# Transformer layer: windowed grouped-query attention with distance bias, then gated feed-forward

A Trainium2 kernel in raw Bass, and a series of changes to it. Each change is traced through the code, then its result is given.

Five engine queues run in parallel and are ordered only by semaphores whose waits name absolute counts. A first stage normalises `x`, projects it and stores q, k and v in DRAM scratch. The second stage runs 16 groups `n` of 32 units `u`: scores in `bank[u % 2]`, `add_bias` and `exps` through four-slot rings, `transpose_p` into `bank[2 + u % 2]`, a split into `pT_hi` and `pT_lo`, and per tile of four units a Pool `finish_o` into one of two `o_out` slots that the sync engine stores. From group 5 on, the output projection of tile t = n − 5 is spread over the units by `STEP`, and `finish_tile` adds the residual. The last stage runs the feed-forward over 11 chunks per batch, with a single `hid` buffer.

## The inputs

The reference program's inputs, by name, type and shape:

~~~text
L0_attn_x: float32 [4, 512, 512]
L0_attn_wq: float32 [2048, 512]
L0_attn_wk: float32 [512, 512]
L0_attn_wv: float32 [512, 512]
L0_attn_wo: float32 [512, 2048]
L0_attn_q_norm_w: float32 [2048]
L0_attn_k_norm_w: float32 [512]
L0_ffn_gate_w: float32 [1408, 512]
L0_ffn_up_w: float32 [1408, 512]
L0_ffn_down_w: float32 [512, 1408]
L0_ffn_gate_s: float32 [1408]
L0_ffn_up_s: float32 [1408]
L0_ffn_down_s: float32 [512]
~~~

## The kernel

This version passes the check below. Parts that the changes do not touch are left out, as marked.

~~~python
from contextlib import ExitStack
import concourse.bass as bass
import numpy as np
from concourse import mybir
F32 = mybir.dt.float32
F32R = mybir.dt.float32r
F16 = mybir.dt.float16
ACT = mybir.ActivationFunctionType
ALU = mybir.AluOpType
P = 128
B, T, D = 4, 512, 512
H, G, HD = 32, 8, 64
REP = H // G
WINDOW = 256
INTER = 1408
KC = D // P
TT = T // P
QC, KVC = H * HD // P, G * HD // P
WQKV = (H + 2 * G) * HD
NB = WINDOW // P + 1
WIN = NB * P
IC = INTER // P
RMS_EPS, LN_EPS = 1e-6, 1e-5
BIG = 1e30
VSCALE = 1024.0
NGEMM = QC + KVC + TT
NSQ = QC + KVC - 2
WBLOCKS = WQKV // T
UNITS = 2 * TT * REP
LAG = TT + 1
STEP = 7
RING = 4
PIECE = 3
DMA = 16
RATIO = 2.0 ** (-8.0 / H)
TINY = 1e-30
CONSTANTS = 6
def projection_schedule():
    k0, q = QC, iter(range(QC))
    order = [("gemm", n) for n in range(k0 + 2)] + [("root", 0)]
    for n, count in zip(range(k0 + 2, NGEMM), (3, 3, 3, 3, 2, 2)):
        order += [("norm", next(q)) for _ in range(count)] + [("gemm", n)]
        if n == k0 + KVC + 1:
            order.append(("root", 1))
    return order + [("norm", f) for f in range(QC, QC + KVC)]
def feed_forward_pieces():
    return [(kind, c, min(PIECE, IC - c)) for c in range(0, IC, PIECE) for kind in ("gate", "up", "down")]
SCHEDULE = projection_schedule()
PIECES = feed_forward_pieces()
def attention_loops(eng, attend):
    attend(0)
    with eng.Fori(1, LAG) as n:
        attend(n)
    attend(LAG, 0)
    with eng.Fori(1, TT) as i:
        attend(LAG + i, i)
    with eng.Fori(0, TT) as i:
        attend(LAG + TT + i, TT + i)
    with eng.Fori(0, TT - 1) as i:
        attend(LAG + 2 * TT + i, 2 * TT + i)
def at_least(eng, sem, value):
    if isinstance(value, int) and value <= 0:
        return
    eng.wait_ge(sem, value)
def part_products(a_hi, a_lo, b_hi, b_lo):
    return ((a_hi, b_hi), (a_lo, b_hi), (a_hi, b_lo))
def window(i):
    first = max(0, i - NB + 1)
    return first, i - first + 1, (first - i + NB - 1) * P
def qk_stores(b, f):
    per_q, per_k = 2 * DMA, 4 * DMA
    in_batch = per_q * (f // 2) if f < QC else per_q * (QC // 2) + per_k * ((f - QC) // 2)
    return (per_q * (QC // 2) + per_k * (KVC // 2)) * b + in_batch
def sandwich_layer(nc, x, wqT, wkT, wvT, woT, q_norm, k_norm, gateT, upT, downT, gate_s, up_s, down_s, out):
# ... lines 75 to 77 left out
    q_scr = nc.dram_tensor("q_scr", [B * H, HD, 2, T], F32, kind="Internal").ap()
    k_scr = nc.dram_tensor("k_scr", [B * G, HD, 2, 2, T], F32, kind="Internal").ap()
    v_scr = nc.dram_tensor("v_scr", [B * G, P, TT, 2 * HD], F16, kind="Internal").ap()
    o_scr = nc.dram_tensor("o_scr", [B * TT, TT, P, 2 * REP * HD], F32, kind="Internal").ap()
    vn_scr = nc.dram_tensor("vn_scr", [P, G * HD], F32, kind="Internal").ap()
    z_scr = nc.dram_tensor("z_scr", [B * TT, P, D], F32, kind="Internal").ap()
    with ExitStack() as ctx:
        def sb(scope, name, shape, dt=F32):
            return scope.enter_context(nc.sbuf_tensor(name, shape, dt))
        def sem(name):
            return ctx.enter_context(nc.semaphore(name))
        def sems(names):
            return [sem(name) for name in names.split()]
        bank = [ctx.enter_context(nc.psum_tensor(f"bank{i}", [P, 512], F32)) for i in range(8)]
# ... lines 92 to 113 left out
            qk_lo = sb(s1, "qk_lo", [P, 2, T], F32R)
            v_out = sb(s1, "v_out", [P, G, 2, HD], F16)
            qn_raw = sb(s1, "qn_raw", [P, QC])
            norm_w = sb(s1, "norm_w", [P, QC + KVC])
        with ExitStack() as s2:
            wo_hi = sb(s2, "wo_hi", [P, QC, D], F32R)
            wo_lo = sb(s2, "wo_lo", [P, QC, D], F32R)
            wo_stage = sb(s2, "wo_stage", [P, 2, D])
            q_st = sb(s2, "q_st", [P, 2, REP, T], F32R)
            k_st = sb(s2, "k_st", [P, 2, 2, T], F32R)
            v_st = sb(s2, "v_st", [P, 2, TT, 2 * HD], F16)
            dist = sb(s2, "dist", [P, WIN])
            slopes = sb(s2, "slopes", [P, H + 4 * REP])
            v_norm = sb(s2, "v_norm", [P, G + 2, HD])
            bias = sb(s2, "bias", [P, 2, REP, WIN])
            u_sb = sb(s2, "u_sb", [P, RING, WIN])
            low = sb(s2, "low", [P, RING])
            p_sb = sb(s2, "p_sb", [P, RING, WIN])
            pT_hi = sb(s2, "pT_hi", [P, RING, WIN], F16)
            pT_lo = sb(s2, "pT_lo", [P, RING, WIN], F16)
            p_sum = sb(s2, "p_sum", [P, TT, REP])
            inv_sum = sb(s2, "inv_sum", [P, 2, REP])
            o_low = sb(s2, "o_low", [P, REP, HD])
            o_raw = sb(s2, "o_raw", [P, 2, REP, HD])
            o_mid = sb(s2, "o_mid", [P, REP, HD])
            o_out = sb(s2, "o_out", [P, 2, REP, HD])
            o_in = sb(s2, "o_in", [P, TT, 2 * REP * HD])
            oT_hi = sb(s2, "oT_hi", [P, 2, 4, P], F32R)
            oT_lo = sb(s2, "oT_lo", [P, 2, 4, P], F32R)
            x_res = sb(s2, "x_res", [P, D])
            y_n = sb(s2, "y_n", [P, D])
            z_out = sb(s2, "z_out", [P, D])
        with ExitStack() as s4:
            gu_hi = sb(s4, "gu_hi", [P, KC, 2, INTER], F32R)
            gu_lo = sb(s4, "gu_lo", [P, KC, 2, INTER], F32R)
            dn_hi = sb(s4, "dn_hi", [P, IC, D], F32R)
            dn_lo = sb(s4, "dn_lo", [P, IC, D], F32R)
            f_stage = sb(s4, "f_stage", [P, 2, KC * PIECE * P])
            zT_hi = sb(s4, "zT_hi", [P, KC, T], F32R)
# ... lines 153 to 159 left out
            z_res = sb(s4, "z_res", [P, TT, D])
            gate_sc = sb(s4, "gate_sc", [P, IC])
            up_sc = sb(s4, "up_sc", [P, IC])
            down_sc = sb(s4, "down_sc", [P, D])
        const_ready, x_loaded, norm_loaded, norm_ready, vn_stored = sems(
# ... lines 165 to 175 left out
        held = sem("held")
        heads_loaded, o_stored, wo_loaded = sems("heads_loaded0 heads_loaded1"), sems("o_stored0 o_stored1"), sems("wo_loaded0 wo_loaded1")
        dist_ready, bias_ready, vn_loaded = sems("dist_ready bias_ready vn_loaded")
        s_psum, u_ready, p_ready, pT_psum, pT_hi_ready, pT_ready, pv_done = sems(
            "s_psum u_ready p_ready pT_psum pT_hi_ready pT_ready pv_done")
        inv_sum_ready, o_low_ready, o_raw_ready, o_mid_ready, o_ready = sems(
            "inv_sum_ready o_low_ready o_raw_ready o_mid_ready o_ready")
        wo_hi_ready, wo_ready, tile_loaded, res1_loaded, oT_psum, oT_hi_ready, oT_ready, oT_used = sems(
            "wo_hi_ready wo_ready tile_loaded res1_loaded oT_psum oT_hi_ready oT_ready oT_used")
        y_stats, y_moments, y_var, y_rstd, y_normed, z_ready, z_stored = sems(
            "y_stats y_moments y_var y_rstd y_normed z_ready z_stored")
        f_loaded = sems("f_loaded0 f_loaded1")
        f_hi_ready, f_ready, scales_loaded, z_loaded, z_stats, z_moments, z_var, z_rstd, z_normed = sems(
            "f_hi_ready f_ready scales_loaded z_loaded z_stats z_moments z_var z_rstd z_normed")
        zT_psum, zT_hi_ready, zT_ready, gu_psum, silu_ready, hid_ready, h_hi_ready, h_ready = sems(
            "zT_psum zT_hi_ready zT_ready gu_psum silu_ready hid_ready h_hi_ready h_ready")
        down_done, ys_ready, f_stats, f_moments, f_var, f_rstd, f_normed, f_sum, res_loaded, out_stored = sems(
            "down_done ys_ready f_stats f_moments f_var f_rstd f_normed f_sum res_loaded out_stored")
        def piece(j):
            kind, at, size = PIECES[j]
            if kind == "down":
                src = f_stage[:, j % 2, 0:size * D].rearrange("p (c d) -> p c d", c=size)
                return src, dn_hi[:, at:at + size], dn_lo[:, at:at + size]
            src = f_stage[:, j % 2, 0:KC * P * size].rearrange("p (k n) -> p k n", k=KC)
            g = ("gate", "up").index(kind)
            return (src, *(w[:, :, g, P * at:P * (at + size)] for w in (gu_hi, gu_lo)))
        block = ctx.enter_context(nc.Block())
        def hold(eng):
            eng.sem_inc(held, 1)
        @block.sync
        def _(sp):
            w_src = [wqT[:, T * j:T * j + T] for j in range(H * HD // T)] + [wkT, wvT]
            def load_weights(j):
                at_least(sp, w_ready, j - 1)
                sp.dma_start(w_stage[:, j % 2], w_src[j].rearrange("(k p) n -> p k n", p=P)).then_inc(w_loaded[j % 2], DMA)
# ... lines 211 to 216 left out
            def project(b, last=False):
                if not last:
                    sp.wait_ge(xT_psum, KC * b + KC)
                    sp.dma_start(x_in[:], x_t[bass.ds(b + 1, 1)].rearrange("a p i d -> p (a i) d")).then_inc(x_loaded, DMA)
                for kind, n in SCHEDULE:
                    if kind == "gemm" and n == QC and isinstance(b, int) and b == 0:
                        sp.wait_ge(v_norm_ready, 1)
                        sp.dma_start(vn_scr, raw[:, QC + KVC - 1]).then_inc(vn_stored, DMA)
# ... lines 225 to 242 left out
            def stage1_stored(eng):
                for s in range(2):
                    eng.wait_ge(qk_stored[s], qk_stores(B, 0))
                eng.wait_ge(v_stored, DMA * B * TT)
                eng.wait_ge(vn_stored, DMA)
            stage1_stored(sp)
            def load_heads(n, s):
                at_least(sp, pv_done, UNITS * (n - 1) + UNITS // 2 * (s + 1))
                g = 2 * n + s
                sp.dma_start(k_st[:, s].bitcast(F32),
                             k_scr[bass.ds(g, 1)].rearrange("a d c t n -> (a d c) t n")).then_inc(heads_loaded[s], DMA)
                sp.dma_start(q_st[:, s].bitcast(F32),
                             q_scr[bass.ds(g * REP, REP)].rearrange("h d t n -> (d t) h n")).then_inc(heads_loaded[s], DMA)
                sp.dma_start(v_st[:, s],
                             v_scr[bass.ds(g, 1)].rearrange("a p i n -> (a p) i n")).then_inc(heads_loaded[s], DMA)
            def store_o(n, s, tiles):
                for i in tiles:
                    sp.wait_ge(o_ready, 2 * TT * n + TT * s + i + 1)
                    sp.dma_start(o_scr[bass.ds(n, 1), i, :, s * REP * HD:(s + 1) * REP * HD].rearrange("a p c -> (a p) c"),
                                 o_out[:, i % 2].rearrange("p r d -> p (r d)")).then_inc(o_stored[i % 2], DMA)
            def load_o(b, i):
                at_least(sp, oT_psum, 4 * (TT * b + i))
                sp.dma_start(o_in[:], o_scr[bass.ds(b * TT, TT), bass.ds(i, 1)].rearrange("g a p c -> p (g a) c")).then_inc(tile_loaded, DMA)
            def load_residual(t):
                at_least(sp, z_ready, t)
                sp.dma_start(x_res[:], x_flat[bass.ds(t, 1)].rearrange("a p d -> (a p) d")).then_inc(res1_loaded, DMA)
            def store_z(t):
                sp.wait_ge(z_ready, t + 1)
                sp.dma_start(z_scr[bass.ds(t, 1)].rearrange("a p d -> (a p) d"), z_out[:]).then_inc(z_stored, DMA)
            def attend(n, tile=None):
                load_heads(n, 0)
                if tile is not None:
                    for k in range(2):
                        sp.wait_ge(o_stored[k], DMA * (4 * (n - 1) + 2 - k))
                    hold(sp)
                    load_o(*tile)
                store_o(n - 1, 0, [TT - 1])
                store_o(n - 1, 1, range(TT - 1))
                load_heads(n, 1)
                if tile is not None:
                    t = TT * tile[0] + tile[1]
                    if not isinstance(t, int):
                        store_z(t - 1)
                    load_residual(t)
                store_o(n - 1, 1, [TT - 1])
                store_o(n, 0, range(TT - 1))
            load_heads(0, 0)
            load_heads(0, 1)
            sp.dma_start(v_norm[:, 0:G].rearrange("p g d -> p (g d)"), vn_scr).then_inc(vn_loaded, DMA)
            sp.dma_start(v_norm[:, G:G + 2].rearrange("p g d -> p (g d)"), vn_scr[:, 0:2 * HD]).then_inc(vn_loaded, DMA)
            for i in range(TT):
                for c in range(QC // TT * i, QC // TT * (i + 1)):
                    at_least(sp, wo_ready, c - 1)
                    sp.dma_start(wo_stage[:, c % 2], woT[P * c:P * c + P, :]).then_inc(wo_loaded[c % 2], DMA)
                if i < TT - 1:
                    store_o(0, 0, [i])
            with sp.Fori(1, LAG) as n:
                attend(n)
            attend(LAG, (0, 0))
            with sp.Fori(1, TT) as i:
                attend(LAG + i, (0, i))
            with sp.Fori(0, TT) as i:
                attend(LAG + TT + i, (1, i))
            with sp.Fori(0, TT - 1) as i:
                attend(LAG + 2 * TT + i, (2, i))
            store_o(B * TT - 1, 0, [TT - 1])
            store_o(B * TT - 1, 1, range(TT))
            for k in range(2):
                sp.wait_ge(o_stored[k], DMA * 4 * B * TT)
# ... lines 312 to 320 left out
            def load_z(tile, m, done):
                sp.dma_start(tile[:], z_scr[bass.ds(TT * m, TT)].rearrange("i p d -> p i d")).then_inc(done, DMA)
# ... lines 323 to 335 left out
            def feed_forward(m, last=False):
                if not last:
                    sp.wait_ge(zT_psum, KC * m + KC)
                    load_z(z_in, m + 1, z_loaded)
                at_least(sp, f_sum, TT * m)
                load_z(z_res, m, res_loaded)
                sp.wait_ge(f_sum, TT * m + TT)
                sp.dma_start(out_t[bass.ds(m, 1)].rearrange("a p i d -> p (a i) d"), y_s[:]).then_inc(out_stored, DMA)
# ... lines 344 to 349 left out
        def _(pool):
# ... lines 351 to 357 left out
                                    pattern=[[-1, P]], channel_multiplier=1).then_inc(const_ready, 1)
            def inverse_root(count, var_ready, value, done):
                pool.wait_ge(var_ready, value)
                nc.gpsimd.tensor_tensor(out=rstd[:, 0:count], in0=var_eps[:, 0:count], in1=minus_half[:, 0:count],
                                        op=ALU.pow).then_inc(done, 1)
            with pool.Fori(0, B) as b:
                inverse_root(TT, ln_var, b + 1, ln_rstd)
            for s in range(2):
                pool.wait_ge(qk_stored[s], qk_stores(B, 0))
            pool.wait_ge(v_stored, DMA * B * TT)
            nc.gpsimd.iota(dist[:], pattern=[[-1, WIN]], base=WINDOW, channel_multiplier=1,
                           allow_small_or_imprecise_dtypes=True).then_inc(dist_ready, 1)
            for h in range(H + 4 * REP):
                nc.gpsimd.memset(slopes[:, h:h + 1], float(np.float32(RATIO ** (h % H)))).then_inc(dist_ready, 1)
            pool.wait_ge(dist_ready, 1 + H + 4 * REP)
            nc.gpsimd.affine_select(out=dist[:], in_=dist[:], compare_op=ALU.is_ge, fill=BIG, base=WINDOW,
                                    pattern=[[-1, WIN]], channel_multiplier=1).then_inc(dist_ready, 1)
            pool.wait_ge(dist_ready, 2 + H + 4 * REP)
            nc.gpsimd.affine_select(out=dist[:], in_=dist[:], compare_op=ALU.is_ge, fill=BIG, base=0,
                                    pattern=[[1, WIN]], channel_multiplier=-1).then_inc(dist_ready, 1)
            pool.wait_ge(dist_ready, 3 + H + 4 * REP)
            def make_bias(n, q, s):
                at_least(pool, u_ready, UNITS * (n - 1) + UNITS // 2 * (s + 1))
                hold(pool)
                nc.gpsimd.tensor_tensor(out=bias[:, s], in0=dist[:].unsqueeze(1).broadcast_to([P, REP, WIN]),
                                        in1=slopes[:, bass.ds(2 * REP * q + REP * s, REP)].unsqueeze(2).broadcast_to([P, REP, WIN]),
                                        op=ALU.mult).then_inc(bias_ready, 1)
            def finish_o(n, q, s, i):
                a = 2 * TT * n + TT * s + i
                pool.wait_ge(inv_sum_ready, a + 1)
                pool.wait_ge(o_raw_ready, a + 1)
                at_least(pool, o_ready, a)
                nc.gpsimd.tensor_tensor(out=o_mid[:], in0=o_raw[:, i % 2],
                                        in1=inv_sum[:, i % 2].unsqueeze(2).broadcast_to([P, REP, HD]),
                                        op=ALU.mult).then_inc(o_mid_ready, 1)
                pool.wait_ge(o_mid_ready, a + 1)
                at_least(pool, o_stored[i % 2], DMA * (TT * n + TT // 2 * s + i // 2))
                hold(pool)
                nc.gpsimd.tensor_tensor(out=o_out[:, i % 2], in0=o_mid[:],
                                        in1=v_norm[:, bass.ds(2 * q + s, 1)].broadcast_to([P, REP, HD]),
                                        op=ALU.mult).then_inc(o_ready, 1)
            def split_wo(c):
                pool.wait_ge(wo_loaded[c % 2], DMA * (c // 2 + 1))
                nc.gpsimd.tensor_copy(wo_hi[:, c], wo_stage[:, c % 2]).then_inc(wo_hi_ready, 1)
                pool.wait_ge(wo_hi_ready, c + 1)
                nc.gpsimd.tensor_tensor(out=wo_lo[:, c], in0=wo_stage[:, c % 2], in1=wo_hi[:, c].bitcast(F32),
                                        op=ALU.subtract).then_inc(wo_ready, 1)
            def finish_tile(t):
                inverse_root(1, y_var, t + 1, y_rstd)
                pool.wait_ge(y_normed, t + 1)
                pool.wait_ge(res1_loaded, DMA * (t + 1))
                at_least(pool, z_stored, DMA * t)
                nc.gpsimd.tensor_tensor(out=z_out[:], in0=y_n[:], in1=x_res[:], op=ALU.add).then_inc(z_ready, 1)
            def attend(n, q, tile=None):
                for i in range(TT // 2, TT):
                    finish_o(n - 1, q - 1, 1, i)
                make_bias(n, q, 1)
                for i in range(TT):
                    finish_o(n, q, 0, i)
                make_bias(n + 1, q + 1, 0)
                for i in range(TT // 2):
                    finish_o(n, q, 1, i)
                if tile is not None:
                    finish_tile(tile)
            make_bias(0, 0, 0)
            make_bias(0, 0, 1)
            pool.wait_ge(vn_loaded, 2 * DMA)
            for i in range(TT):
                for c in range(QC // TT * i, QC // TT * (i + 1)):
                    split_wo(c)
                finish_o(0, 0, 0, i)
            make_bias(1, 1, 0)
            for i in range(TT // 2):
                finish_o(0, 0, 1, i)
            with pool.Fori(1, LAG) as n:
                attend(n, n)
            attend(LAG, 1, 0)
            with pool.Fori(1, TT) as i:
                attend(LAG + i, i + 1, i)
            with pool.Fori(0, TT) as i:
                attend(LAG + TT + i, i + 1, TT + i)
            with pool.Fori(0, TT - 1) as i:
                attend(LAG + 2 * TT + i, i + 1, 2 * TT + i)
            for i in range(TT // 2, TT):
                finish_o(B * TT - 1, TT - 1, 1, i)
            with pool.Fori(B * TT - LAG, B * TT) as t:
                finish_tile(t)
            inverse_root(TT, z_var, 1, z_rstd)
            def feed_forward(m, last=False):
                if not last:
                    inverse_root(TT, z_var, m + 2, z_rstd)
                inverse_root(TT, f_var, m + 1, f_rstd)
                pool.wait_ge(res_loaded, DMA * (m + 1))
                for i in range(TT):
                    pool.wait_ge(f_normed, TT * m + i + 1)
                    nc.gpsimd.tensor_tensor(out=y_s[:, i], in0=y_s[:, i], in1=z_res[:, i], op=ALU.add).then_inc(f_sum, 1)
# ... lines 454 to 457 left out
        def _(act):
            act.wait_ge(const_ready, CONSTANTS)
            nc.scalar.activation(warm[:], ones[:, 0:1], ACT.Sqrt)
            def round_xT(b):
                for kc in range(KC):
                    act.wait_ge(xT_psum, KC * b + kc + 1)
                    nc.scalar.activation(xT_hi[:, kc], bank[4 + kc % 2][:], ACT.Copy).then_inc(xT_hi_ready, 1)
            def norm_of_v():
                act.wait_ge(w_loaded[1], DMA * WBLOCKS // 2)
                for kc in range(KC):
                    nc.scalar.activation(raw[:, QC + kc], w_stage[:, 1, kc], ACT.Square).then_inc(v_squared, 1)
                act.wait_ge(v_norm_psum, 1)
                nc.scalar.activation(raw[:, QC + KVC - 1], bank[7][:], ACT.Sqrt, scale=VSCALE ** -2,
                                     bias=eps_tiny[:]).then_inc(v_norm_ready, 1)
            def project(b, last=False):
                first = isinstance(b, int) and b == 0
                for kind, n in SCHEDULE:
                    if kind == "norm":
# ... lines 476 to 501 left out
                    elif kind == "gemm":
# ... lines 503 to 505 left out
                        nc.scalar.activation(v_out[:, :, 0], bank[n % 4][:].rearrange("p (g d) -> p g d", g=G),
                                             ACT.Copy).then_inc(v_hi_ready, 1)
                if not last:
                    round_xT(b + 1)
            round_xT(0)
# ... lines 511 to 514 left out
            nc.scalar.activation(warm[:], ones[:, 0:1], ACT.Exp)
            def exps(n, u):
                A, i, r = UNITS * n + u, u // REP % TT, u % REP
                a, w = 2 * TT * n + u // REP, P * window(i)[1]
                act.wait_ge(u_ready, A + 1)
                at_least(act, pT_psum, A - RING + 1)
                if r == 0:
                    at_least(act, inv_sum_ready, a - TT + 1)
                nc.scalar.activation(p_sb[:, u % RING, 0:w], u_sb[:, u % RING, 0:w], ACT.Exp, scale=-1.0,
                                     bias=low[:, u % RING:u % RING + 1],
                                     accum_out=p_sum[:, i, r:r + 1]).then_inc(p_ready, 1)
            def round_pT(n, u):
                A, w = UNITS * n + u, P * window(u // REP % TT)[1]
                act.wait_ge(pT_psum, A + 1)
                at_least(act, pv_done, A - RING + 1)
                nc.scalar.activation(pT_hi[:, u % RING, 0:w], bank[2 + u % 2][:, 0:w], ACT.Copy).then_inc(pT_hi_ready, 1)
            def copy_low(n, u):
                act.wait_ge(pv_done, UNITS * n + u + 1)
                at_least(act, o_raw_ready, 2 * TT * n + u // REP)
                nc.scalar.activation(o_low[:], bank[4 + u // REP % 2][:].rearrange("p (r t d) -> p r t d", r=REP, t=2)[:, :, 1],
                                     ACT.Copy).then_inc(o_low_ready, 1)
            def round_oT(t, m):
                act.wait_ge(oT_psum, 4 * t + m + 1)
                at_least(act, oT_used, 4 * t + m - 1)
                nc.scalar.activation(oT_hi[:, m % 2].rearrange("p c n -> p (c n)"), bank[6][:], ACT.Copy).then_inc(oT_hi_ready, 1)
            def attend(n, tile=None):
                for u in range(UNITS):
                    exps(n, u)
                    for lag, work in ((2, round_pT), (5, copy_low)):
                        nn, uu = (n, u - lag) if u >= lag else (n - 1, UNITS + u - lag)
                        if not (isinstance(nn, int) and nn < 0) and (work is round_pT or uu % REP == REP - 1):
                            work(nn, uu)
                    if tile is not None and u % STEP == 2 and u // STEP < 4:
                        round_oT(tile, u // STEP)
            attention_loops(act, attend)
            round_pT(B * TT - 1, UNITS - 2)
            copy_low(B * TT - 1, UNITS - 1 - REP)
            round_pT(B * TT - 1, UNITS - 1)
            copy_low(B * TT - 1, UNITS - 1)
            with act.Fori(B * TT - LAG, B * TT) as t:
                for m in range(4):
                    round_oT(t, m)
            nc.scalar.activation(warm[:], ones[:, 0:1], ACT.Silu)
            def round_zT(m):
                for kc in range(KC):
                    act.wait_ge(zT_psum, KC * m + kc + 1)
                    nc.scalar.activation(zT_hi[:, kc], bank[kc][:], ACT.Copy).then_inc(zT_hi_ready, 1)
            def feed_forward(m, last=False):
                for c in range(IC):
                    C = IC * m + c
                    if isinstance(m, int) and m == 0 and c % PIECE == 0:
                        for j in range(c, c + 3):
                            kind, at, size = PIECES[j]
                            act.wait_ge(f_loaded[j % 2], DMA * (j // 2 + 1))
                            src, hi, _ = piece(j)
                            nc.scalar.activation(hi, src, ACT.Copy).then_inc(f_hi_ready, 1)
                    if isinstance(m, int) and m == 0 and c == 0:
                        act.wait_ge(scales_loaded, 3 * DMA)
                    act.wait_ge(gu_psum, 2 * C + 1)
# ... lines 574 to 577 left out
                    nc.scalar.activation(h_hi[:, c % 2], hid[:], ACT.Copy).then_inc(h_hi_ready, 1)
                if not last:
                    round_zT(m + 1)
            round_zT(0)
# ... lines 582 to 586 left out
        def _(dve):
# ... lines 588 to 598 left out
            def layer_norm(k, dst, src, i, rstd_ready, normed):
                dve.wait_ge(rstd_ready, k + 1)
                nc.vector.tensor_scalar(dst, src, moments[:, i, 0:1], rstd[:, i:i + 1], ALU.subtract, ALU.mult).then_inc(normed, 1)
            def stats_x(b):
                layer_stats(b, x_loaded, DMA * (b + 1), [x_in[:, i] for i in range(TT)], ln_stats, ln_moments, ln_var)
            def norm_x(b):
                for i in range(TT):
                    layer_norm(b, x_in[:, i], x_in[:, i], i, ln_rstd, ln_done)
            def split_xT(b):
                for kc in range(KC):
                    dve.wait_ge(xT_hi_ready, KC * b + kc + 1)
                    nc.vector.tensor_tensor(xT_lo[:, kc], bank[4 + kc % 2][:], xT_hi[:, kc].bitcast(F32), ALU.subtract).then_inc(xT_ready, 1)
# ... lines 611 to 622 left out
            def split_raw(b, f):
                dve.wait_ge(qk_hi_ready, (QC + KVC) * b + f + 1)
                nc.vector.tensor_tensor(qk_lo[:, f % 2], raw[:, f], qk_hi[:, f % 2].bitcast(F32), ALU.subtract).then_inc(qk_ready, 1)
            def project(b, last=False):
                first = isinstance(b, int) and b == 0
                for kind, n in SCHEDULE:
                    if kind == "norm":
                        dve.wait_ge(inv_ready, 2 * b + n // QC + 1)
                        nc.vector.scalar_tensor_tensor(raw[:, n], raw[:, n], norm_w[:, n:n + 1], inv_rms[:, n // QC],
                                                       ALU.mult, ALU.mult).then_inc(scaled, 1)
                        if n not in (0, QC):
                            split_raw(b, n - 1)
                        if n in (QC - 1, QC + KVC - 1):
# ... lines 636 to 639 left out
                    elif n < QC + KVC:
                        if first and n % 4 == 0:
                            split_weights(n // 4)
                        if first and n == QC + 2:
                            split_weights(WBLOCKS - 1)
                        if not last and n == QC:
                            stats_x(b + 1)
                        if n not in (0, QC):
                            m = n - 1 - n // QC
                            dve.wait_ge(sq_ready, (QC + KVC) * b + n + 1)
                            at_least(dve, acc_ready, NSQ * b + m)
                            nc.vector.tensor_tensor(sum_sq[:, n // QC], sum_sq[:, n // QC], square[:, m % 2], ALU.add).then_inc(acc_ready, 1)
                        if not last and n == QC + KVC - 1:
                            norm_x(b + 1)
                    else:
                        dve.wait_ge(v_hi_ready, TT * b + n - QC - KVC + 1)
                        nc.vector.tensor_tensor(v_out[:, :, 1], bank[n % 4][:].rearrange("p (g d) -> p g d", g=G), v_out[:, :, 0],
                                                ALU.subtract).then_inc(v_ready, 1)
                if not last:
                    split_xT(b + 1)
            stats_x(0)
# ... lines 661 to 669 left out
            def add_bias(n, u):
                A, i = UNITS * n + u, u // REP % TT
                _, tiles, at = window(i)
                w = P * tiles
                if u % (UNITS // 2) == 0:
                    dve.wait_ge(bias_ready, 2 * n + 2 * u // UNITS + 1)
                dve.wait_ge(s_psum, A + 1)
                at_least(dve, p_ready, A - RING + 1)
                hold(dve)
                nc.vector.tensor_tensor_reduce(out=u_sb[:, u % RING, 0:w], in0=bank[u % 2][:, 0:w],
                                               in1=bias[:, 2 * u // UNITS, u % REP, at:at + w], scale=1.0, scalar=BIG,
                                               op0=ALU.add, op1=ALU.min, accum_out=low[:, u % RING:u % RING + 1]).then_inc(u_ready, 1)
            def split_pT(n, u):
                w = P * window(u // REP % TT)[1]
                dve.wait_ge(pT_hi_ready, UNITS * n + u + 1)
                nc.vector.tensor_tensor(pT_lo[:, u % RING, 0:w], bank[2 + u % 2][:, 0:w], pT_hi[:, u % RING, 0:w],
                                        ALU.subtract).then_inc(pT_ready, 1)
            def invert_sums(n, u):
                a = 2 * TT * n + u // REP
                dve.wait_ge(p_ready, UNITS * n + u + 1)
                at_least(dve, o_mid_ready, a - 1)
                nc.vector.reciprocal(inv_sum[:, u // REP % 2], p_sum[:, u // REP % TT]).then_inc(inv_sum_ready, 1)
            def add_low(n, u):
                a = 2 * TT * n + u // REP
                dve.wait_ge(o_low_ready, a + 1)
                at_least(dve, o_mid_ready, a - 1)
                nc.vector.tensor_tensor(o_raw[:, u // REP % 2],
                                        bank[4 + u // REP % 2][:].rearrange("p (r t d) -> p r t d", r=REP, t=2)[:, :, 0],
                                        o_low[:], ALU.add).then_inc(o_raw_ready, 1)
            def split_oT(t, m):
                dve.wait_ge(oT_hi_ready, 4 * t + m + 1)
                nc.vector.tensor_tensor(oT_lo[:, m % 2].rearrange("p c n -> p (c n)"), bank[6][:],
                                        oT_hi[:, m % 2].rearrange("p c n -> p (c n)").bitcast(F32), ALU.subtract).then_inc(oT_ready, 1)
            def norm_y(t):
                layer_stats(t, oT_used, 4 * t + 4, [bank[7][:]], y_stats, y_moments, y_var)
                at_least(dve, z_ready, t)
                layer_norm(t, y_n[:], bank[7][:], 0, y_rstd, y_normed)
            def attend(n, tile=None):
                for u in range(UNITS):
                    add_bias(n, u)
                    for lag, work in ((1, invert_sums), (3, split_pT), (5, add_low)):
                        nn, uu = (n, u - lag) if u >= lag else (n - 1, UNITS + u - lag)
                        if not (isinstance(nn, int) and nn < 0) and (work is split_pT or uu % REP == REP - 1):
                            work(nn, uu)
                    if tile is not None and u % STEP == 3 and u // STEP < 4:
                        split_oT(tile, u // STEP)
                if tile is not None:
                    norm_y(tile)
            attention_loops(dve, attend)
            invert_sums(B * TT - 1, UNITS - 1)
            split_pT(B * TT - 1, UNITS - 3)
            add_low(B * TT - 1, UNITS - 1 - REP)
            split_pT(B * TT - 1, UNITS - 2)
            split_pT(B * TT - 1, UNITS - 1)
            add_low(B * TT - 1, UNITS - 1)
            with dve.Fori(B * TT - LAG, B * TT) as t:
                for m in range(4):
                    split_oT(t, m)
                norm_y(t)
            def stats_z(m):
                layer_stats(m, z_loaded, DMA * (m + 1), [z_in[:, i] for i in range(TT)], z_stats, z_moments, z_var)
            def norm_z(m):
                for i in range(TT):
                    layer_norm(m, z_in[:, i], z_in[:, i], i, z_rstd, z_normed)
            def split_zT(m):
                for kc in range(KC):
                    dve.wait_ge(zT_hi_ready, KC * m + kc + 1)
                    nc.vector.tensor_tensor(zT_lo[:, kc], bank[kc][:], zT_hi[:, kc].bitcast(F32), ALU.subtract).then_inc(zT_ready, 1)
            def feed_forward(m, last=False):
                first = isinstance(m, int) and m == 0
                for c in range(IC):
                    C = IC * m + c
                    if first and c % PIECE == 0:
                        for j in range(c, c + 3):
                            src, hi, lo = piece(j)
                            dve.wait_ge(f_hi_ready, j + 1)
                            nc.vector.tensor_tensor(lo, src, hi.bitcast(F32), ALU.subtract).then_inc(f_ready, 1)
                    if not last and c == IC - 2:
                        stats_z(m + 1)
                    if not last and c == IC - 1:
                        norm_z(m + 1)
                    dve.wait_ge(gu_psum, 2 * C + 2)
                    dve.wait_ge(silu_ready, C + 1)
                    at_least(dve, h_ready, C)
                    nc.vector.scalar_tensor_tensor(hid[:], bank[2 * (c % 2) + 1][:], up_sc[:, c:c + 1], silu[:],
                                                   ALU.mult, ALU.mult).then_inc(hid_ready, 1)
                    dve.wait_ge(h_hi_ready, C + 1)
                    nc.vector.tensor_tensor(h_lo[:, c % 2], hid[:], h_hi[:, c % 2].bitcast(F32), ALU.subtract).then_inc(h_ready, 1)
                if not last:
                    split_zT(m + 1)
                dve.wait_ge(down_done, IC * (m + 1))
                at_least(dve, out_stored, DMA * m)
                for i in range(TT):
                    nc.vector.tensor_tensor(y_s[:, i], bank[4 + i][:], down_sc[:], ALU.mult).then_inc(ys_ready, 1)
                layer_stats(m, ys_ready, TT * (m + 1), [y_s[:, i] for i in range(TT)], f_stats, f_moments, f_var)
                for i in range(TT):
# ... lines 766 to 775 left out
        def _(pe):
            pe.wait_ge(const_ready, CONSTANTS)
            def transpose_x(b):
                for kc in range(KC):
                    pe.wait_ge(ln_done, TT * b + TT)
                    at_least(pe, xT_ready, KC * b + kc - 1)
                    for i in range(TT):
                        last = nc.tensor.transpose(bank[4 + kc % 2][:, P * i:P * i + P], x_in[:, i, P * kc:P * kc + P], ident[:])
                    last.then_inc(xT_psum, 1)
            def sum_squares(b, n):
                pe.wait_ge(acc_ready, NSQ * b + (NSQ if n else QC - 1))
                pe.wait_ge(sq_ready, (QC + KVC) * b + (QC + KVC if n else QC))
                at_least(pe, root_ready, 2 * (b - 1) + n + 1)
                if n and isinstance(b, int) and b == 0:
                    pe.wait_ge(v_norm_ready, 1)
                nc.tensor.matmul(bank[6 + n][:], ones[:], sum_sq[:, n], start=True, stop=True).then_inc(ssq_psum, 1)
            def project(b, last=False):
                first = isinstance(b, int) and b == 0
                for n in range(NGEMM):
                    if first and n == QC:
# ... lines 796 to 820 left out
                    if n == QC + KVC:
                        sum_squares(b, 1)
                if not last:
                    transpose_x(b + 1)
            transpose_x(0)
# ... lines 826 to 840 left out
            def transpose_p(n, u):
                A, tiles = UNITS * n + u, window(u // REP % TT)[1]
                pe.wait_ge(p_ready, A + 1)
                at_least(pe, pT_ready, A - 1)
                for j in range(tiles):
                    mm = nc.tensor.transpose(bank[2 + u % 2][:, P * j:P * j + P], p_sb[:, u % RING, P * j:P * j + P], ident[:])
                mm.then_inc(pT_psum, 1)
# ... lines 848 to 860 left out
            def transpose_o(t, m):
                if m == 0:
                    pe.wait_ge(tile_loaded, DMA * (t + 1))
                at_least(pe, oT_ready, 4 * t + m)
                for c in range(4):
                    mm = nc.tensor.transpose(bank[6][:, P * c:P * c + P], o_in[:, m, P * c:P * c + P], ident[:])
                mm.then_inc(oT_psum, 1)
            def project_o(t, m, c):
                if m == 0 and c == 0:
                    at_least(pe, y_normed, t)
                    if isinstance(t, int):
                        pe.wait_ge(wo_ready, QC)
                if c == 0:
                    pe.wait_ge(oT_ready, 4 * t + m + 1)
# ... lines 875 to 880 left out
            def attend(n, tile=None):
                for u in range(UNITS):
                    scores(n, u)
                    for lag, work in ((2, transpose_p), (4, weigh_values)):
                        nn, uu = (n, u - lag) if u >= lag else (n - 1, UNITS + u - lag)
                        if not (isinstance(nn, int) and nn < 0):
                            work(nn, uu)
                    if tile is not None:
                        if u % STEP == 1 and u // STEP < 4:
                            transpose_o(tile, u // STEP)
                        m, c = divmod(u - 4, STEP)
                        if m in range(4) and c < 4:
                            project_o(tile, m, c)
# ... lines 894 to 905 left out
            def transpose_z(m):
                pe.wait_ge(z_normed, TT * m + TT)
                for kc in range(KC):
                    at_least(pe, hid_ready, IC * m if kc < 2 else IC * m - 1)
                    for i in range(TT):
                        mm = nc.tensor.transpose(bank[kc][:, P * i:P * i + P], z_in[:, i, P * kc:P * kc + P], ident[:])
                    mm.then_inc(zT_psum, 1)
            def gate_and_up(m, c):
                C = IC * m + c
# ... lines 915 to 924 left out
            def down(m, c):
                pe.wait_ge(h_ready, IC * m + c + 1)
                for i in range(TT):
                    if c == 0:
# ... lines 929 to 948 left out
def kernel(L0_attn_x, L0_attn_wq, L0_attn_wk, L0_attn_wv, L0_attn_wo, L0_attn_q_norm_w, L0_attn_k_norm_w,
# ... lines 950 to 952 left out
    def columns(a):
        return a.reshape(-1, P).T
# ... lines 955 to 962 left out
    args = {name: nc.dram_tensor(name, a.shape, mybir.dt.from_np(a.dtype), kind="ExternalInput").ap() for name, a in arrays.items()}
    out = nc.dram_tensor("out", (B, T, D), F32, kind="ExternalOutput").ap()
# ... lines 965 to 968 left out
~~~

## The check

Each version is built for the chip and then run in the instruction-level simulator with its race detector on. The run must end, and the outputs must be finite and agree with the reference within bounds. A version can fail by a data race (a PSUM bank conflict among them), a semaphore race, a deadlock, NaN or inf, wrong values, a read of memory that it has not written, or a refusal by the build. The simulator fills memory that was never written with NaN and refuses most reads of bytes that still belong to an earlier tile.

## Change 1, to the kernel above

This one passes the check and is taken as given; a later change starts from it.

~~~diff
--- before.py
+++ after.py
@@ -539,10 +539,9 @@
                 nc.scalar.activation(oT_hi[:, m % 2].rearrange("p c n -> p (c n)"), bank[6][:], ACT.Copy).then_inc(oT_hi_ready, 1)
             def attend(n, tile=None):
                 for u in range(UNITS):
-                    exps(n, u)
-                    for lag, work in ((2, round_pT), (5, copy_low)):
+                    for lag, work in ((2, round_pT), (0, exps), (5, copy_low)):
                         nn, uu = (n, u - lag) if u >= lag else (n - 1, UNITS + u - lag)
-                        if not (isinstance(nn, int) and nn < 0) and (work is round_pT or uu % REP == REP - 1):
+                        if not (isinstance(nn, int) and nn < 0) and (work is not copy_low or uu % REP == REP - 1):
                             work(nn, uu)
                     if tile is not None and u % STEP == 2 and u // STEP < 4:
                         round_oT(tile, u // STEP)
@@ -707,7 +706,7 @@
             def attend(n, tile=None):
                 for u in range(UNITS):
                     add_bias(n, u)
-                    for lag, work in ((1, invert_sums), (3, split_pT), (5, add_low)):
+                    for lag, work in ((2, split_pT), (1, invert_sums), (5, add_low)):
                         nn, uu = (n, u - lag) if u >= lag else (n - 1, UNITS + u - lag)
                         if not (isinstance(nn, int) and nn < 0) and (work is split_pT or uu % REP == REP - 1):
                             work(nn, uu)
@@ -717,9 +716,8 @@
                     norm_y(tile)
             attention_loops(dve, attend)
             invert_sums(B * TT - 1, UNITS - 1)
-            split_pT(B * TT - 1, UNITS - 3)
+            split_pT(B * TT - 1, UNITS - 2)
             add_low(B * TT - 1, UNITS - 1 - REP)
-            split_pT(B * TT - 1, UNITS - 2)
             split_pT(B * TT - 1, UNITS - 1)
             add_low(B * TT - 1, UNITS - 1)
             with dve.Fori(B * TT - LAG, B * TT) as t:
~~~

## Change 2, to the kernel above

~~~diff
--- before.py
+++ after.py
@@ -123,7 +123,7 @@
             k_st = sb(s2, "k_st", [P, 2, 2, T], F32R)
             v_st = sb(s2, "v_st", [P, 2, TT, 2 * HD], F16)
             dist = sb(s2, "dist", [P, WIN])
-            slopes = sb(s2, "slopes", [P, H + 4 * REP])
+            slopes = sb(s2, "slopes", [P, H + 2 * REP])
             v_norm = sb(s2, "v_norm", [P, G + 2, HD])
             bias = sb(s2, "bias", [P, 2, REP, WIN])
             u_sb = sb(s2, "u_sb", [P, RING, WIN])
@@ -290,12 +290,10 @@
             load_heads(0, 1)
             sp.dma_start(v_norm[:, 0:G].rearrange("p g d -> p (g d)"), vn_scr).then_inc(vn_loaded, DMA)
             sp.dma_start(v_norm[:, G:G + 2].rearrange("p g d -> p (g d)"), vn_scr[:, 0:2 * HD]).then_inc(vn_loaded, DMA)
-            for i in range(TT):
-                for c in range(QC // TT * i, QC // TT * (i + 1)):
-                    at_least(sp, wo_ready, c - 1)
-                    sp.dma_start(wo_stage[:, c % 2], woT[P * c:P * c + P, :]).then_inc(wo_loaded[c % 2], DMA)
-                if i < TT - 1:
-                    store_o(0, 0, [i])
+            for c in range(QC):
+                at_least(sp, wo_ready, c - 1)
+                sp.dma_start(wo_stage[:, c % 2], woT[P * c:P * c + P, :]).then_inc(wo_loaded[c % 2], DMA)
+            store_o(0, 0, range(TT - 1))
             with sp.Fori(1, LAG) as n:
                 attend(n)
             attend(LAG, (0, 0))
@@ -367,15 +365,15 @@
             pool.wait_ge(v_stored, DMA * B * TT)
             nc.gpsimd.iota(dist[:], pattern=[[-1, WIN]], base=WINDOW, channel_multiplier=1,
                            allow_small_or_imprecise_dtypes=True).then_inc(dist_ready, 1)
-            for h in range(H + 4 * REP):
+            for h in range(H + 2 * REP):
                 nc.gpsimd.memset(slopes[:, h:h + 1], float(np.float32(RATIO ** (h % H)))).then_inc(dist_ready, 1)
-            pool.wait_ge(dist_ready, 1 + H + 4 * REP)
+            pool.wait_ge(dist_ready, 1 + H + 2 * REP)
             nc.gpsimd.affine_select(out=dist[:], in_=dist[:], compare_op=ALU.is_ge, fill=BIG, base=WINDOW,
                                     pattern=[[-1, WIN]], channel_multiplier=1).then_inc(dist_ready, 1)
-            pool.wait_ge(dist_ready, 2 + H + 4 * REP)
+            pool.wait_ge(dist_ready, 2 + H + 2 * REP)
             nc.gpsimd.affine_select(out=dist[:], in_=dist[:], compare_op=ALU.is_ge, fill=BIG, base=0,
                                     pattern=[[1, WIN]], channel_multiplier=-1).then_inc(dist_ready, 1)
-            pool.wait_ge(dist_ready, 3 + H + 4 * REP)
+            pool.wait_ge(dist_ready, 3 + H + 2 * REP)
             def make_bias(n, q, s):
                 at_least(pool, u_ready, UNITS * (n - 1) + UNITS // 2 * (s + 1))
                 hold(pool)
@@ -409,14 +407,12 @@
                 at_least(pool, z_stored, DMA * t)
                 nc.gpsimd.tensor_tensor(out=z_out[:], in0=y_n[:], in1=x_res[:], op=ALU.add).then_inc(z_ready, 1)
             def attend(n, q, tile=None):
-                for i in range(TT // 2, TT):
+                make_bias(n, q, 0)
+                for i in range(TT):
                     finish_o(n - 1, q - 1, 1, i)
                 make_bias(n, q, 1)
                 for i in range(TT):
                     finish_o(n, q, 0, i)
-                make_bias(n + 1, q + 1, 0)
-                for i in range(TT // 2):
-                    finish_o(n, q, 1, i)
                 if tile is not None:
                     finish_tile(tile)
             make_bias(0, 0, 0)
@@ -426,9 +422,6 @@
                 for c in range(QC // TT * i, QC // TT * (i + 1)):
                     split_wo(c)
                 finish_o(0, 0, 0, i)
-            make_bias(1, 1, 0)
-            for i in range(TT // 2):
-                finish_o(0, 0, 1, i)
             with pool.Fori(1, LAG) as n:
                 attend(n, n)
             attend(LAG, 1, 0)
@@ -438,7 +431,7 @@
                 attend(LAG + TT + i, i + 1, TT + i)
             with pool.Fori(0, TT - 1) as i:
                 attend(LAG + 2 * TT + i, i + 1, 2 * TT + i)
-            for i in range(TT // 2, TT):
+            for i in range(TT):
                 finish_o(B * TT - 1, TT - 1, 1, i)
             with pool.Fori(B * TT - LAG, B * TT) as t:
                 finish_tile(t)
@@ -547,9 +540,8 @@
                     if tile is not None and u % STEP == 2 and u // STEP < 4:
                         round_oT(tile, u // STEP)
             attention_loops(act, attend)
-            round_pT(B * TT - 1, UNITS - 2)
-            copy_low(B * TT - 1, UNITS - 1 - REP)
-            round_pT(B * TT - 1, UNITS - 1)
+            for uu in range(UNITS - 2, UNITS):
+                round_pT(B * TT - 1, uu)
             copy_low(B * TT - 1, UNITS - 1)
             with act.Fori(B * TT - LAG, B * TT) as t:
                 for m in range(4):
@@ -717,10 +709,8 @@
                     norm_y(tile)
             attention_loops(dve, attend)
             invert_sums(B * TT - 1, UNITS - 1)
-            split_pT(B * TT - 1, UNITS - 3)
-            add_low(B * TT - 1, UNITS - 1 - REP)
-            split_pT(B * TT - 1, UNITS - 2)
-            split_pT(B * TT - 1, UNITS - 1)
+            for u in range(UNITS - 3, UNITS):
+                split_pT(B * TT - 1, u)
             add_low(B * TT - 1, UNITS - 1)
             with dve.Fori(B * TT - LAG, B * TT) as t:
                 for m in range(4):
@@ -744,13 +734,12 @@
                             src, hi, lo = piece(j)
                             dve.wait_ge(f_hi_ready, j + 1)
                             nc.vector.tensor_tensor(lo, src, hi.bitcast(F32), ALU.subtract).then_inc(f_ready, 1)
-                    if not last and c == IC - 2:
+                    if not last and c == IC // 2:
                         stats_z(m + 1)
-                    if not last and c == IC - 1:
+                    if not last and c == IC // 2 + 1:
                         norm_z(m + 1)
                     dve.wait_ge(gu_psum, 2 * C + 2)
                     dve.wait_ge(silu_ready, C + 1)
-                    at_least(dve, h_ready, C)
                     nc.vector.scalar_tensor_tensor(hid[:], bank[2 * (c % 2) + 1][:], up_sc[:, c:c + 1], silu[:],
                                                    ALU.mult, ALU.mult).then_inc(hid_ready, 1)
                     dve.wait_ge(h_hi_ready, C + 1)
~~~

The change shortens `slopes`, regroups the `wo` loads, `make_bias` and `finish_o`, rewrites the closing attention calls, moves `stats_z` and `norm_z` earlier, and drops a wait on `h_ready`. Two things are to be checked: whether the `wo_stage` loads and `split_wo` can all proceed given `finish_o`'s wait on `o_stored`, and whether `copy_low` and `add_low` still run for every tile of the last group.

The sync engine now issues all `QC` = 16 `wo_stage` loads before any `store_o`, and load c waits for `wo_ready` ≥ c − 1. Pool alternates four `split_wo` calls with one `finish_o(0, 0, 0, i)`. After chunks 0 to 11, `wo_ready` is 12 and Pool is in `finish_o` for i = 2, which reuses `o_out` slot 0 and waits for `o_stored[0]` ≥ 16. Only `store_o` of tile 0 supplies that, and it stands behind load 15.

The sync engine gets through load 13 (`wo_ready` ≥ 12) and stops at load 14, which needs 13. The thirteenth increment is `split_wo(12)`, behind Pool's stalled `finish_o`. Sync waits for Pool and Pool for sync; the Vector engine then runs out of `o_mid_ready`, and the others stall behind it.

In the last group the loops bring `copy_low` and `add_low` to unit 23. The closing calls name only unit 31, so unit 27 is lost: `copy_low` waits for `o_raw_ready` ≥ 127 against 126. That is a second deadlock, and the dropped `h_ready` wait leaves `hid` unguarded, but both lie behind the circle in group 0.

Verdict: it deadlocks.

Result: the version deadlocked.

~~~text
DeadlockException: Deadlock detected!
simulate(): machine quiescent with 23 timeline(s) still parked — deadlock:
  core 0 I-10157: parked on DeviceAcquire { device: Engine { engine: PE, component: WAIT_STAGE }, role: OTHER, parts: DeviceParts { mask: 65535, mode: 0 } }
  core 0 I-10157: parked on SemWait { wait: SyncWait { sync_type: semaphore, id: 152, ant_name: Some("pT_ready"), wait_mode: sem_ge_imm, wait_value: Some(22), wait_reg: None }, receive_overhead_ns: 29 }
  core 0 I-10158: parked on DeviceAcquire { device: Engine { engine: PE, component: WAIT_STAGE }, role: OTHER, parts: DeviceParts { mask: 65535, mode: 0 } }
  core 0 I-10160: parked on DeviceAcquire { device: Engine { engine: PE, component: WAIT_STAGE }, role: OTHER, parts: DeviceParts { mask: 65535, mode: 0 } }
[cut]
~~~

## Change 3, on top of change 1

~~~diff
--- before.py
+++ after.py
@@ -28,7 +28,8 @@
 WBLOCKS = WQKV // T
 UNITS = 2 * TT * REP
 LAG = TT + 1
-STEP = 7
+STEP = 6
+START = 2
 RING = 4
 PIECE = 3
 DMA = 16
~~~

The change sets `STEP` to 6, spacing the output-projection work closer together among the attention units, and defines `START`, which no printed line reads. Two things are to be checked: whether `oT_hi`, `oT_lo` and `bank[6]` are rewritten only after their last readers finish, and whether `transpose_o`, `round_oT`, `split_oT` and `project_o` at their new units wait without a cycle beside the earlier `split_pT`.

`bank[6]` is written by `transpose_o(t, m)` after `oT_ready` ≥ 4t + m, so after `split_oT` of the piece before; that split itself waited for `oT_hi_ready`, so both readers of the bank are done. `round_oT(t, m)` rewrites `oT_hi[:, m % 2]` after `oT_used` ≥ 4t + m − 1, which covers the projection of the piece two before. `split_oT` writes the same slot of `oT_lo` behind that `round_oT`. These counts hold whatever unit a call is issued in, so no slot is rewritten early.

With `STEP` = 6, `transpose_o` stands in unit 6m + 1, `round_oT` in 6m + 2, `split_oT` in 6m + 3 and `project_o` in 6m + 4 to 6m + 7. In Vector step 6m + 3, `split_pT` of unit 6m + 1 comes before `split_oT`. It needs `round_pT` from Scalar step 6m + 3, and that needs `transpose_p` from TensorE step 6m + 3. TensorE first waits for that `split_oT` in step 6m + 4, behind that transpose. `round_oT` needs the projection of piece m − 2, which ended in unit 6m − 5. The final `project_o` is in unit 25, before `norm_y` asks for `oT_used` ≥ 4t + 4. No circle forms.

Verdict: it passes the check.

Result: the version passed the check.

## Change 4, to the kernel above

~~~diff
--- before.py
+++ after.py
@@ -438,7 +438,7 @@
                 attend(LAG + TT + i, i + 1, TT + i)
             with pool.Fori(0, TT - 1) as i:
                 attend(LAG + 2 * TT + i, i + 1, 2 * TT + i)
-            for i in range(TT // 2, TT):
+            for i in range(TT):
                 finish_o(B * TT - 1, TT - 1, 1, i)
             with pool.Fori(B * TT - LAG, B * TT) as t:
                 finish_tile(t)
~~~

After the Pool engine's attention loops, the closing `finish_o` calls for the last group's second head now cover all `TT` tiles instead of the upper half. Two things are to be checked: whether each tile of that head passes through `finish_o` exactly once, counting the calls in `attend`, and whether the waits on `o_mid_ready`, `o_ready` and `o_stored` still order every access to `o_mid` and `o_out`.

Pool's `attend` for group 15 already calls `finish_o(n, q, 1, i)` for i = 0 and 1, so `o_ready` and `o_mid_ready` stand at 126 when the closing loop begins. `range(TT)` finishes those two tiles again. The repeat for i = 0 has a = 124: it waits for `inv_sum_ready` ≥ 125, `o_raw_ready` ≥ 125 and `o_ready` ≥ 124, all met long before. It then reads `o_raw[:, 0]`.

The Vector engine's next writer of that slot is `add_low(B * TT - 1, UNITS - 1 - REP)`, tile 126, which waits for `o_mid_ready` ≥ 125, also met. Pool's preceding `finish_tile` waited for `y_normed` ≥ 11, so it knows the Vector engine only through `norm_y(10)`, and this `add_low` comes after it. Write and read of `o_raw` are unordered.

`o_mid` and `o_out` lose their order too. The wait `o_mid_ready` ≥ 125 passes before the repeat's own multiply counts, and `o_stored[0]` ≥ 16 · 62 does not include the 63rd store, which reads the `o_out` slot being rewritten. Those accesses follow the read of `o_raw`, so `o_raw` is met first.

Verdict: it fails with a data race.

Result: the version failed with a data race.

~~~text
RaceCondition: Single-core race (core 0)
READ(o_raw) without proper synchronization with prior op WRITE(o_raw) which is DVE instruction #2216, but this READ is only synchronized with DVE instructions through #2213.
Prior Instruction I-8275 : DVE TensorTensor wait:S[o_mid_ready]>=125 out=[dt.float32@o_raw_set:[[512, 128], [1, 256]]] in=[dt.float32@bank4_set:[[512, 128], [128, 4], [1, 64]], dt.float32@o_low_set:[[256, 128], [1, 256]]] op=AluOpType.add  update:S[o_raw_ready]++1
Current Instruction I-2423 :  PL TensorTensor wait:S[o_ready]>=124 out=[dt.float32@o_mid_set:[[256, 128], [1, 256]]] in=[dt.float32@o_raw_set:[[512, 128], [1, 256]], dt.float32@inv_sum_set:[[8, 128], [1, 4], [0, 64]]] op=AluOpType.mult  update:S[o_mid_ready]++1
~~~

## Change 5, to the kernel above

~~~diff
--- before.py
+++ after.py
@@ -750,7 +750,6 @@
                         norm_z(m + 1)
                     dve.wait_ge(gu_psum, 2 * C + 2)
                     dve.wait_ge(silu_ready, C + 1)
-                    at_least(dve, h_ready, C)
                     nc.vector.scalar_tensor_tensor(hid[:], bank[2 * (c % 2) + 1][:], up_sc[:, c:c + 1], silu[:],
                                                    ALU.mult, ALU.mult).then_inc(hid_ready, 1)
                     dve.wait_ge(h_hi_ready, C + 1)
~~~

The change removes the Vector engine's wait on `h_ready` before the `scalar_tensor_tensor` that writes `hid` in `feed_forward`. Two things are to be checked: whether the previous chunk's subtraction into `h_lo` has finished reading `hid` before that write under the remaining waits, and whether the Scalar engine's copy of `hid` into `h_hi` is likewise finished by then.

`hid` is a single buffer. For each chunk the Vector engine writes it with `scalar_tensor_tensor`, then reads it in the subtraction into `h_lo[:, c % 2]`, which increments `h_ready`. At m = 0, c = 1 no piece is split and no statistics are taken, so the write of chunk 1 directly follows the subtraction of chunk 0 on the queue. Its remaining waits are `gu_psum` ≥ 4 and `silu_ready` ≥ 2. They announce chunk 1's banks and `silu`, and the subtraction increments neither. The semaphore it does increment, `h_ready`, is no longer waited for here.

Queue position does not replace that wait. The Trainium skill, on the page "VectorE: DVE Perf Modes", calls the drain between two Vector operations a gap between starts and not a fence for data. The write of `hid` is therefore unordered against the subtraction's read of it, which the race detector refuses.

The Scalar engine's copy into `h_hi` is covered: the subtraction of chunk 0 waited for `h_hi_ready` ≥ 1 earlier on the same Vector queue, so the copy had finished. The race is between the two Vector instructions on `hid`.

Verdict: it fails with a data race.

Result: the version failed with a data race.

~~~text
RaceCondition: Single-core race (core 0)
WRITE(hid) without proper synchronization with prior op READ(hid) which is DVE instruction #2281, but this WRITE is only synchronized with DVE instructions through #2280.
Prior Instruction I-8350 : DVE TensorTensor wait:S[h_hi_ready]>=1 out=[dt.float32r@h_lo_set:[[1024, 128], [1, 512]]] in=[dt.float32@hid_set:[[512, 128], [1, 512]], dt.float32@h_hi_set:[[1024, 128], [1, 512]]] op=AluOpType.subtract  update:S[h_ready]++1
[cut]
~~~

## Change 6, to the kernel above

~~~diff
--- before.py
+++ after.py
@@ -28,7 +28,8 @@
 WBLOCKS = WQKV // T
 UNITS = 2 * TT * REP
 LAG = TT + 1
-STEP = 7
+STEP = 6
+START = 2
 RING = 4
 PIECE = 3
 DMA = 16
~~~

The change lowers `STEP` from 7 to 6, which shifts the units at which the output-projection work is issued, and adds a constant `START` that no printed line uses. Two things are to be checked: whether the waits on `oT_psum`, `oT_ready` and `oT_used` can all be met with `transpose_o` for the next `m` preceding `project_o(t, m, 3)`, and whether `oT_hi` and `oT_lo` slots outlive their reads.

With `STEP` = 6, TensorE issues `transpose_o(t, m)` in unit 6m + 1 and `project_o(t, m, c)` in unit 6m + 4 + c. In unit 6m + 7 the transposes of piece m + 1 thus come before `project_o(t, m, 3)`. They wait for `oT_ready` ≥ 4t + m + 1, the count that `project_o(t, m, 0)` had already waited for three units earlier, so they never stall there. `round_oT` of piece m + 1 follows in Scalar unit 6m + 8 and waits for `oT_used` ≥ 4t + m, the projection of piece m − 1, complete on the queue by unit 6m + 1. `split_oT` stands in Vector unit 6m + 9, before `project_o` of that piece in 6m + 10. The last projection is in unit 25, and `norm_y` asks for `oT_used` ≥ 4t + 4 after unit 31.

Slot `m % 2` of `oT_hi` is read by `split_oT(t, m)` and `project_o(t, m, c)`. Its next writer, `round_oT` of piece m + 2, waits for `oT_used` ≥ 4t + m + 1, and the projection had itself waited for the split. `oT_lo` is rewritten by `split_oT` behind that same `round_oT`, through `oT_hi_ready`. Both slots last through their reads.

Verdict: it passes the check.

Result: the version passed the check.
